# A change to a kernel

A Trainium2 kernel in raw Bass. Each change is traced through the code before it is run; then its result is given, and at the end why.

## The inputs

From the reference program:

~~~python
kernel_name = 'mk_adaln_ffn_d4_seqx_r8_621cd3'
~~~

The reference program's inputs, by name, type and shape:

~~~text
x: float32 [4, 256, 256]
fside_BxSxS_0: float32 [4, 256, 256]
cond_512: float32 [4, 64]
L0_cond_w: float32 [256]
L0_cond_u: float32 [256]
L0_ffn_gate_weight: float32 [128, 256]
L0_ffn_gate_up_proj: float32 [48, 192, 256]
L0_ffn_down_proj: float32 [48, 256, 96]
L0_ffn_old_to_new: int32 [128]
L1_cond_w: float32 [256]
L1_cond_u: float32 [256]
L1_ffn_router_w: float32 [8, 256]
L1_ffn_wg: float32 [8, 256, 176]
L1_ffn_wu: float32 [8, 256, 176]
L1_ffn_wd: float32 [8, 176, 256]
L1_ffn_sg: float32 [256, 352]
L1_ffn_su: float32 [256, 352]
L1_ffn_sd: float32 [352, 256]
L2_cond_w: float32 [256]
L2_cond_u: float32 [256]
L2_ffn_gate_w: float32 [14, 256]
L2_ffn_cls_w: float32 [14, 256]
L2_ffn_extra_scale: float32 [14]
L2_ffn_extra_bias: float32 [14]
L2_ffn_wg: float32 [14, 176, 256]
L2_ffn_wu: float32 [14, 176, 256]
L2_ffn_wd: float32 [14, 256, 176]
L2_ffn_sg: float32 [352, 256]
L2_ffn_su: float32 [352, 256]
L2_ffn_sd: float32 [256, 352]
L3_cond_w: float32 [256]
L3_cond_u: float32 [256]
L3_ffn_gate_weight: float32 [16, 256]
L3_ffn_fc_up_blocks_scale: float32 [16, 16, 128]
L3_ffn_fc_up_global_scale: float32 [1]
L3_ffn_fc_down_blocks_scale: float32 [16, 8, 256]
L3_ffn_fc_down_global_scale: float32 [1]
L3_ffn_fc_up_qweights: int32 [16, 256, 128]
L3_ffn_fc_down_qweights: int32 [16, 128, 256]
~~~

## The kernel

This version passes the check below. Parts that the changes do not touch are left out, as marked.

~~~python
from contextlib import ExitStack
import concourse.bass as bass
from concourse import mybir
P = 128
NB, NT, C = 4, 256, 256
TOK = NB * NT
KT = C // P
HALF = TOK // 2
TT = TOK // P
NL = 4
TD = 64
UNITS = KT * NB
WKV_IN = [(UNITS, 2 * UNITS), (0, 0), (3 * UNITS, UNITS), (0, 0)]
HB = 4
E0, KEPT, TOP0, CAP, I0 = 128, 48, 8, 96, 96
E1, I1, SH1 = 8, 176, 352
E2, I2, SH2 = 14, 176, 352
E3, I3, GROUP = 16, 128, 16
EPS = 1e-20
CH = [KEPT * I0 // P, -(-(E1 * I1 + SH1) // P), (E2 * I2 + SH2) // P, E3]
C0 = [sum(CH[:l]) for l in range(NL)]
S0 = [2 * c for c in C0]
GLU = C0[3]
KG = [2 * KEPT, 2 * (E1 + 1), 2 * (E2 + 1), 2 * E3]
UPC = 2 * KT * P
DN0 = UPC + P
WC = DN0 + C
GW = [E0, E1, 2 * E2, E3]
G0 = [sum(GW[:l]) for l in range(NL)]
NG = P // GROUP
QLOADS = 2 + KT + 1
assert all(c % 2 == 0 for c in CH)
F32, F32R, BF16, I32, U32 = (mybir.dt.float32, mybir.dt.float32r, mybir.dt.bfloat16,
                             mybir.dt.int32, mybir.dt.uint32)
ALU = mybir.AluOpType
ACT = mybir.ActivationFunctionType
AX = mybir.AxisListType.X
# ... lines 38 to 60 stand in the diff
        def sb(name, shape, dt=F32):
            return ctx.enter_context(nc.sbuf_tensor(name, shape, dt))
        def sem(name):
            return ctx.enter_context(nc.semaphore(name))
        x = sb("x", [P, KT, TOK])
        cnd = sb("cnd", [P, KT, TOK])
        c_hi = sb("c_hi", [P, KT, TOK], F32R)
        c_lo = sb("c_lo", [P, KT, TOK], F32R)
        R = sb("R", [P, NL * UNITS, NT])
        fs = sb("fs", [P, UNITS, NT])
# ... lines 71 to 81 left out
        wus = sb("wus", [P, NL, 2, KT])
# ... lines 83 to 91 left out
        act_g = sb("act_g", [P, 2, HALF])
        t = sb("t", [P, 2, HALF])
        h = sb("h", [P, 2, HALF])
        h_hi = sb("h_hi", [P, HB, HALF], F32R)
        h_lo = sb("h_lo", [P, HB, HALF], F32R)
        gws = sb("gws", [P, KT, sum(GW)])
        gates = sb("gates", [P, TOK], F32R)
        lg = sb("lg", [P, TT, E0])
        ex = sb("ex", [P, TT, E0])
# ... lines 101 to 107 stand in the diff
        r8 = sb("r8", [P, 4, TT])
        rcs = sb("rcs", [P, 2, E2])
        gsc = sb("gsc", [P, 2])
        keep_i = sb("keep_i", [P, E0], I32)
        keep = sb("keep", [P, 2, E0])
        o2n_ci = sb("o2n_ci", [P, 1], I32)
        o2n_c = sb("o2n_c", [P, 1])
        remap = sb("remap", [P, 2, 2 * KEPT], F32R)
        ident_s = sb("ident_s", [P, P])
        tri_s = sb("tri_s", [P, P])
        tri16 = sb("tri16", [P, P], BF16)
        ones16 = sb("ones16", [P, P], BF16)
        iota_s = sb("iota_s", [P, E0])
        y_ps = ctx.enter_context(nc.psum_tensor("y_ps", [P, KT, 2, HALF], F32))
        g_ps = ctx.enter_context(nc.psum_tensor("g_ps", [P, 2, HALF], F32))
        u_ps = ctx.enter_context(nc.psum_tensor("u_ps", [P, HALF], F32))
        r_ps = ctx.enter_context(nc.psum_tensor("r_ps", [P, 512], F32))
        in_x, in_fs, in_te, in_wu = sem("in_x"), sem("in_fs"), sem("in_te"), sem("in_wu")
        in_gw, in_rc = sem("in_gw"), sem("in_rc")
        raw_in = [sem("raw_in0"), sem("raw_in1")]
        q_in = [sem("q_in0"), sem("q_in1")]
        up_hi_ready, up_lo_ready, w_deq = sem("up_hi_ready"), sem("up_lo_ready"), sem("w_deq")
        down_hi_ready, down_lo_ready = sem("down_hi_ready"), sem("down_lo_ready")
        w_deq_part, sum_ready = sem("w_deq_part"), sem("sum_ready")
        g_ready, u_ready, gate_ready = sem("g_ready"), sem("u_ready"), sem("gate_ready")
        act_ready, t_ready, h_ready = sem("act_ready"), sem("t_ready"), sem("h_ready")
        h_hi_ready, h_lo_ready, y_done = sem("h_hi_ready"), sem("h_lo_ready"), sem("y_done")
        x_ready, sig_ready, c_ready = sem("x_ready"), sem("sig_ready"), sem("c_ready")
# ... lines 136 to 142 stand in the diff
        dif_ready, scan_ready, num_ready, R_ready = (sem("dif_ready"), sem("scan_ready"),
                                                     sem("num_ready"), sem("R_ready"))
        out_done = sem("out_done")
        block = ctx.enter_context(nc.Block())
# ... lines 147 to 152 stand in the diff
        def _(sp):
            def load_glu(c, slot):
                wait(sp, down_lo_ready, c - 1)
                sp.dma_start(raw[:, slot, :], wglu[bass.ds(c, 1)].rearrange("a p n -> p (a n)")
# ... lines 157 to 161 left out
            sp.dma_start(wus[:, :, :, :].rearrange("p a b c -> p (a b c)"), wu).then_inc(in_wu, 16)
# ... lines 163 to 175 left out
            def load_q(e, slot):
# ... lines 177 to 179 left out
                for k in range(KT + 1):
# ... lines 181 to 183 left out
                    src = src.rearrange("a g n -> (a g) n").unsqueeze(1).to_broadcast([NG, GROUP, n])
# ... lines 185 to 194 left out
            for n, (hf, m) in enumerate(BLOCKS):
                sp.wait_ge(x_ready, (NL - 1) * len(BLOCKS) + n + 1)
                sp.dma_start(out[m, :, hf * HALF:(hf + 1) * HALF], blk(x, hf, m)).then_inc(out_done, 16)
            sp.wait_ge(out_done, 16 * len(BLOCKS))
        @block.tensor
        def _(pe):
            def split_mm(dst, w_at, rhs_hi, rhs_lo, start, stop):
                n = 0
                for slot, cols, k in w_at:
                    for w, r in ((w_hi, rhs_hi), (w_hi, rhs_lo), (w_lo, rhs_hi)):
                        n += 1
                        mm = pe.matmul(dst, w[:, slot, cols], r(k), start=start and n == 1,
# ... lines 207 to 213 stand in the diff
                def hi(kt):
                    return c_hi[:, kt, tok]
                def lo(kt):
# ... lines 217 to 223 stand in the diff
                elif k < 2:
                    pe.wait_ge(h_ready, S0[3])
                else:
                    pe.wait_ge(act_ready, gs - 1)
                split_mm(g_ps[:, par, :], [(slot, col(j), j) for j in range(KT)], hi, lo,
                         True, True).then_inc(g_ready, 1)
                if layer < 3:
                    wait(pe, t_ready, gs)
# ... lines 232 to 249 stand in the diff
                for m in range(KT):
                    mm = split_mm(y_ps[:, m, hf, :], [(slot, slice(DN0 + m * P, DN0 + (m + 1) * P), 0)],
# ... lines 252 to 334 stand in the diff
                if glu:
                    act.wait_ge(raw_in[slot], (c - slot) * 8 + 16)
                    act.activation(w_hi[:, slot, 0:DN0], raw[:, slot, 0:DN0], ACT.Copy
                                   ).then_inc(up_hi_ready, 1)
                else:
                    act.wait_ge(w_deq, c - GLU + 1)
                    act.activation(w_hi[:, slot, 0:C], raw[:, slot, 0:C], ACT.Copy)
                    act.activation(w_hi[0:KG[3], slot, UPC:DN0], raw_sel[:, slot, :], ACT.Copy
                                   ).then_inc(up_hi_ready, 1)
# ... lines 344 to 392 stand in the diff
            act.activation(wexp[:, :, :], wexp[:, :, :], ACT.Exp, scale=-1.0).then_inc(wexp_ready, 1)
            act.wait_ge(kexp_ready, 1)
            act.activation(ek[:, :, :], ek[:, :, :], ACT.Exp).then_inc(kexp_ready, 1)
# ... lines 396 to 428 stand in the diff
            def link(ins):
                count[0] += 1
                ins.then_inc(dve_done, 1)
                dve.wait_ge(dve_done, count[0])
            def scans(q, src_q, buf):
                dec = decay[:, bass.ds(q, 1)].to_broadcast([P, NT])
                for n, (src, rev) in enumerate(((ekv, ekv_rev), (ek, ek_rev))):
                    dve.tensor_tensor_scan(fwd[:, buf, n, :], dec, unit(src, src_q), 0.0, ALU.mult, ALU.add)
                    last = dve.tensor_tensor_scan(bwd[:, buf, n, ::-1], dec, unit(rev, src_q), 0.0,
# ... lines 438 to 445 left out
            def ratio(q, buf):
                dve.wait_ge(R_ready, q * 3 + 2)
                dve.scalar_tensor_tensor(out=unit(R, q), in0=fwd[:, buf, 0, :],
                                         scalar=oscale[:, bass.ds(q, 1)], in1=fwd[:, buf, 1, :],
                                         op0=ALU.mult, op1=ALU.mult).then_inc(R_ready, 1)
                dve.wait_ge(R_ready, q * 3 + 3)
            dve.wait_ge(in_te, 16)
            dve.tensor_reduce(tfs[:, :], te[:, :, :], AX, ALU.add).then_inc(tf_ready, 1)
            dve.wait_ge(in_fs, 16)
            dve.tensor_scalar(ek[:, :, :], fs[:, :, :], 30.0, None, ALU.min).then_inc(kexp_ready, 1)
# ... lines 456 to 464 stand in the diff
            dve.tensor_copy(tri16[:, :], tri_s[:, :])
            dve.memset(ones16[:, :], 1.0)
            dve.tensor_copy(o2n_c[:, :], o2n_ci[:, :])
            link(dve.tensor_copy(keep[:, 0, :], keep_i[:, :]))
# ... lines 469 to 482 left out
            dve.tensor_tensor(decay[:, :].rearrange("p (a b) -> p a b", b=NB),
                              tdec[:, :].unsqueeze(1).to_broadcast(shape),
                              wexp[:, :, :].rearrange("p l k -> p (l k)").unsqueeze(2).to_broadcast(shape),
                              ALU.mult)
# ... lines 487 to 494 stand in the diff
                    ratio(i * 2 + r, r)
            scans(UNITS - 1, UNITS - 1, 1)
# ... lines 497 to 516 stand in the diff
                    ins = dve.max(v8[:, i, :], src[:, i, 0:n])
                link(ins)
                for i in range(TT):
                    ins = dve.max_index(i8[:, i, :], v8[:, i, :], src[:, i, 0:n])
# ... lines 521 to 528 left out
            def parts(g, n, one):
                if one:
                    link(dve.memset(g[:, :, n:n + 1], 1.0))
                    n += 1
                link(dve.tensor_copy(gcat[:, :, 0:n], g[:, :, 0:n]))
                dve.tensor_tensor(gcat[:, :, n:2 * n], g[:, :, 0:n], gcat[:, :, 0:n].bitcast(F32),
                                  ALU.subtract).then_inc(gcat_ready, 1)
# ... lines 536 to 578 stand in the diff
                    link(dve.reciprocal(r8[:, 3, :], r8[:, 1, :]))
                    link(dve.tensor_tensor(ex[:, :, 0:n], ex[:, :, 0:n], spread(r8[:, 3, :], n), ALU.mult))
                    link(dve.tensor_tensor(lg[:, :, 0:n], ex[:, :, 0:n],
                                           rcs[:, 1:2, :].to_broadcast([P, TT, n]), ALU.add))
                    top2(lg, n)
                    link(dve.tensor_tensor(ex[:, :, 0:n], ex[:, :, 0:n],
# ... lines 585 to 601 stand in the diff
                                              in1=r8[:, 2, :], op0=ALU.mult, op1=ALU.add))
                link(dve.reciprocal(r8[:, 3, :], r8[:, 2, :]))
                link(dve.tensor_tensor(ex[:, :, 0:n], ex[:, :, 0:n], spread(r8[:, 3, :], n), ALU.mult))
                parts(ex, n, layer == 1)
            def dequantize(e, slot):
                dve.wait_ge(q_in[slot], (e - slot) * (8 * QLOADS) + 16 * QLOADS)
                dve.wait_ge(down_lo_ready, e + (GLU - 1))
                up, dn = raw[:, slot, 0:C], raw[:, slot, DN0:WC]
                dve.scalar_tensor_tensor(out=up, in0=raw_q[:, slot, 0:C], scalar=-8.0,
                                         in1=raw_s[:, slot, 0:C], op0=ALU.add, op1=ALU.mult)
                dve.scalar_tensor_tensor(out=dn, in0=raw_q[:, slot, C:2 * C], scalar=-8.0,
                                         in1=raw_s[:, slot, C:2 * C], op0=ALU.add, op1=ALU.mult
                                         ).then_inc(w_deq_part, 1)
                dve.wait_ge(w_deq_part, e * 2 + 1)
                dve.tensor_scalar(up, up, gsc[:, 0:1], None, ALU.mult).then_inc(w_deq_part, 1)
                dve.tensor_scalar(dn, dn, gsc[:, 1:2], None, ALU.mult).then_inc(w_deq, 1)
            def weights_lo(slot, cols, hi_sem, lo_sem, c):
                dve.wait_ge(hi_sem, c + 1)
                dve.tensor_tensor(w_lo[:, slot, cols], raw[:, slot, cols],
                                  w_hi[:, slot, cols].bitcast(F32), ALU.subtract).then_inc(lo_sem, 1)
            def wkv(q, k):
                if k == 0:
                    scans(q, q % UNITS, 0)
                if k == 2:
# ... lines 626 to 667 stand in the diff
                return pool.tensor_tensor(dst, src, hi.bitcast(F32), ALU.subtract)
            def wkv_dif(q, src_q, buf):
                e, dv, d = unit(R, q), dif[:, buf, 0, :], dif[:, buf, 1, :]
                pool.tensor_tensor(d, e, unit(ek, src_q), ALU.subtract).then_inc(dif_ready, 1)
                pool.wait_ge(dif_ready, q * 2 + 1)
                pool.tensor_tensor(dv, d, unit(fs, src_q), ALU.mult).then_inc(dif_ready, 1)
# ... lines 674 to 701 left out
                def body(gs, c, k):
                    pool.wait_ge(h_hi_ready, gs + 1)
                    lo_part(h_lo[:, k % HB, :], h[:, k % 2, :], h_hi[:, k % HB, :]).then_inc(h_lo_ready, 1)
# ... lines 705 to 723 left out
    return sels, sel3, np.eye(P, dtype=np.float32), tri, iota
# ... lines 725 to 727 left out
    gate, up = (np.pad(a, ((0, 0), (0, pad))) for a in (gate, up))
    down = np.pad(down, ((0, pad), (0, 0)))
# ... lines 730 to 780 left out
~~~

## The check

Each version is built for the chip and then run in the instruction-level simulator with its race detector on. The run must end, and the outputs must be finite and agree with the reference within bounds. A version can fail by a data race, a semaphore race, a deadlock, NaN or inf, wrong values, a read of memory that it has not written, or a refusal by the build. The simulator fills memory that was never written with NaN and refuses most reads of bytes that still belong to an earlier tile.

## Change 1, to the kernel above

~~~diff
--- before.py
+++ after.py
@@ -38,23 +38,28 @@
 def wait(eng, sem, value):
     if not isinstance(value, int) or value > 0:
         eng.wait_ge(sem, value)
-def steps(eng, layer, body, behind=None):
+def place(layer, k):
+    if k < 4 or k >= 2 * CH[layer] - 4:
+        return k // 4 * 2 + k % 2, k % 4 // 2
+    return k // 2, k % 2
+def steps(eng, layer, body, behind=None, head=4):
     s0, c0, n = S0[layer], C0[layer], 2 * CH[layer]
-    for k in range(4):
-        body(s0 + k, c0 + k // 2, k)
+    for k in range(head):
+        body(s0 + k, c0 + place(layer, k)[0], k)
     q0, units = WKV_IN[layer]
-    split = 1 + (units if behind else 0)
-    if split > 1:
-        with eng.Fori(1, split) as i:
+    first, end = head // 4, n // 4 - 1
+    split = first + (units if behind else 0)
+    if split > first:
+        with eng.Fori(first, split) as i:
             for k in range(4):
-                body(i * 4 + (s0 + k), i * 2 + (c0 + k // 2), k + 4)
-                behind(i + (q0 - 1), k)
-    if split < n // 4 - 1:
-        with eng.Fori(split, n // 4 - 1) as i:
+                body(i * 4 + (s0 + k), i * 2 + (c0 + k // 2), head + k)
+                behind(i + (q0 - first), k)
+    if split < end:
+        with eng.Fori(split, end) as i:
             for k in range(4):
-                body(i * 4 + (s0 + k), i * 2 + (c0 + k // 2), k + 4)
+                body(i * 4 + (s0 + k), i * 2 + (c0 + k // 2), head + k)
     for k in range(n - 4, n):
-        body(s0 + k, c0 + k // 2, k)
+        body(s0 + k, c0 + place(layer, k)[0], k)
 def build(nc, xT, fT, cond, wu, o2n_row, o2n_col, gwT, rconst, gscale, wglu, wq, s_up, s_down, sel3,
           ident, tri, iota, out):
     with ExitStack() as ctx:
@@ -101,7 +106,7 @@
         sel = sb("sel", [P, TT, E0])
         sel16 = sb("sel16", [P, TT, E0], BF16)
         gcat = sb("gcat", [P, TT, E0], F32R)
-        gold = h_hi[:, :, :].rearrange("p (a b) n -> p a (b n)", a=2)
+        gold = h_hi[:, :, :].rearrange("p (a b) n -> p a b n", a=2)
         v8 = sb("v8", [P, TT, 8])
         i8 = sb("i8", [P, TT, 8], U32)
         if8 = sb("if8", [P, TT, 2])
@@ -136,7 +141,7 @@
         c_hi_ready, c_lo_ready = sem("c_hi_ready"), sem("c_lo_ready")
         logits_ready, lgt, rexp, rpe, gcat_ready = (sem("logits_ready"), sem("lgt"), sem("rexp"),
                                                     sem("rpe"), sem("gcat_ready"))
-        turned, gates_ready = sem("turned"), sem("gates_ready")
+        turned, gates_ready, gold_ready = sem("turned"), sem("gates_ready"), sem("gold_ready")
         dve_done, act_done = sem("dve_done"), sem("act_done")
         tf_ready, kexp_ready, ekv_ready = sem("tf_ready"), sem("kexp_ready"), sem("ekv_ready")
         uk_ready, euk_ready, wexp_ready = sem("uk_ready"), sem("euk_ready"), sem("wexp_ready")
@@ -147,6 +152,8 @@
         BLOCKS = [(hf, m) for hf in range(2) for m in range(KT)]
         def blk(tensor, hf, m):
             return tensor[:, m, hf * HALF:(hf + 1) * HALF]
+        def of_half(hf):
+            return slice(hf * TT // 2, (hf + 1) * TT // 2)
         def unit(tensor, q):
             return tensor[:, bass.ds(q, 1), :].rearrange("p a n -> p (a n)")
         @block.sync
@@ -207,7 +214,8 @@
                                        stop=stop and n == 3 * len(w_at), skip_group_check=True)
                 return mm
             def up(layer, gs, c, k):
-                hf, par, slot = k % 2, k % 2, (k // 2) % 2
+                off, hf = place(layer, k)
+                par, slot = k % 2, off % 2
                 tok = slice(hf * HALF, (hf + 1) * HALF)
                 def col(j):
                     return slice(j * P, (j + 1) * P)
@@ -217,7 +225,7 @@
                     return c_lo[:, kt, tok]
                 if hf == 0:
                     pe.wait_ge(up_lo_ready, c + 1)
-                if k < 2:
+                if k in (0, 2):
                     pe.wait_ge(c_lo_ready, 4 * layer + 2 * hf + 2)
                 if layer < 3:
                     wait(pe, h_ready, gs - 1)
@@ -232,18 +240,20 @@
                     split_mm(u_ps[:, :], [(slot, col(KT + j), j) for j in range(KT)], hi, lo,
                              True, True).then_inc(u_ready, 1)
             def gate(layer, gs, c, k):
-                hf, par, slot = k % 2, k % 2, (k // 2) % 2
+                off, hf = place(layer, k)
+                par, slot = k % 2, off % 2
                 tok = slice(hf * HALF, (hf + 1) * HALF)
-                if k < 1:
-                    pe.wait_ge(gates_ready, 2 * layer + 2)
+                if k in (0, 2):
+                    pe.wait_ge(gates_ready, 2 * layer + hf + 1)
                 wait(pe, act_ready, gs + 1)
                 if layer == 3:
                     wait(pe, h_ready, gs)
                 pe.matmul(g_ps[:, par, :] if layer < 3 else u_ps[:, :],
                           w_hi[0:KG[layer], slot, UPC:DN0], gates[0:KG[layer], tok],
                           start=True, stop=True, skip_group_check=True).then_inc(gate_ready, 1)
-            def down(gs, c, k, start):
-                hf, slot = k % 2, (k // 2) % 2
+            def down(layer, gs, c, k):
+                off, hf = place(layer, k)
+                slot, start = off % 2, k in (0, 2)
                 if hf == 0:
                     pe.wait_ge(down_lo_ready, c + 1)
                 pe.wait_ge(h_lo_ready, gs + 1)
@@ -252,83 +262,93 @@
                                   lambda _: h_hi[:, k % HB, :], lambda _: h_lo[:, k % HB, :], start,
                                   False)
                 mm.then_inc(y_done, 1)
-            def logits(layer, dst, tiles, n0):
-                for i in tiles:
-                    for kt in range(KT):
-                        mm = pe.matmul(dst(i), cnd[:, kt, i * P:(i + 1) * P],
-                                       gws[:, kt, G0[layer]:G0[layer] + GW[layer]],
-                                       start=kt == 0, stop=kt == KT - 1, skip_group_check=True)
-                return mm
-            def router(layer):
-                pe.wait_ge(c_ready, 4 * layer + 4)
-                if layer == 0:
+            def logits(layer, hf):
+                pe.wait_ge(c_ready, 4 * layer + 2 * hf + 2)
+                if layer == 0 and hf == 0:
                     pe.wait_ge(in_gw, 16)
                 n = GW[layer]
-                if layer:
-                    logits(layer, lambda i: r_ps[:, i * n:(i + 1) * n], range(TT), 0
-                           ).then_inc(logits_ready, 1)
-                else:
-                    yf = y_ps[:, 0, :, :].rearrange("p a n -> p (a n)")
-                    logits(0, lambda i: yf[:, i * n:(i + 1) * n], range(TT), 0).then_inc(logits_ready, 1)
-            def positions():
-                pos = y_ps[:, 1, :, :].rearrange("p a n -> p (a n)")
-                pe.wait_ge(rpe, 1)
-                for i in range(TT):
+                for i in range(TT)[of_half(hf)]:
+                    o = (i % (TT // 2) if layer == 0 else i) * n
+                    for kt in range(KT):
+                        mm = pe.matmul(y_ps[:, 0, hf if layer == 0 else 0, o:o + n],
+                                       cnd[:, kt, i * P:(i + 1) * P],
+                                       gws[:, kt, G0[layer]:G0[layer] + n],
+                                       start=kt == 0, stop=kt == KT - 1, skip_group_check=True)
+                if layer == 0 or hf == 1:
+                    mm.then_inc(logits_ready, 1)
+            def positions(hf):
+                pe.wait_ge(rpe, hf + 1)
+                for i in range(TT)[of_half(hf)]:
                     for j in range(i + 1):
-                        mm = pe.matmul(pos[:, i * E0:(i + 1) * E0],
-                                       (tri16 if j == i else ones16)[:, :], sel16[:, j, :],
-                                       start=j == 0, stop=j == i, skip_group_check=True)
+                        o = i % (TT // 2) * E0
+                        mm = pe.matmul(y_ps[:, 1, hf, o:o + E0], (tri16 if j == i else ones16)[:, :],
+                                       sel16[:, j, :], start=j == 0, stop=j == i, skip_group_check=True)
                 mm.then_inc(logits_ready, 1)
+            def turn0(hf):
+                pe.wait_ge(gcat_ready, hf + 1)
+                for part, src in enumerate((gcat[:, :, :].bitcast(F32), lg[:, :, :])):
+                    for i in range(TT // 2):
+                        mm = pe.transpose(y_ps[:, part, hf, i * P:(i + 1) * P],
+                                          src[:, hf * (TT // 2) + i, :], ident_s[:, :])
+                mm.then_inc(turned, 1)
+            def renumber(hf):
+                pe.wait_ge(gold_ready, hf * 2 + 2)
+                if hf:
+                    pe.wait_ge(gates_ready, 1)
+                for part in range(2):
+                    mm = pe.matmul(r_ps[0:KG[0], :], remap[:, part, :], gold[:, hf, part, :],
+                                   start=part == 0, stop=part == 1, skip_group_check=True)
+                mm.then_inc(turned, 1)
             def turn(layer):
-                if layer == 0:
-                    yf = y_ps[:, :, :, :].rearrange("p a b n -> p (a b n)")
-                    pe.wait_ge(gcat_ready, 1)
-                    gh = [gcat[:, :, :].bitcast(F32), lg[:, :, :]]
-                    for part in range(2):
-                        for i in range(TT):
-                            mm = pe.transpose(yf[:, part * TOK + i * P:part * TOK + (i + 1) * P],
-                                              gh[part][:, i, :], ident_s[:, :])
-                    mm.then_inc(turned, 1)
-                    pe.wait_ge(rexp, 5)
-                    for hf in range(2):
-                        if hf:
-                            pe.wait_ge(gates_ready, 1)
-                        for part in range(2):
-                            mm = pe.matmul(r_ps[0:KG[0], :], remap[:, part, :],
-                                           gold[:, part, hf * HALF:(hf + 1) * HALF],
-                                           start=part == 0, stop=part == 1, skip_group_check=True)
-                        mm.then_inc(turned, 1)
-                    return
-                pe.wait_ge(gcat_ready, 1 + layer)
+                pe.wait_ge(gcat_ready, 2 + layer)
                 kg = KG[layer]
-                for hf in range(2):
-                    if hf:
-                        pe.wait_ge(gates_ready, 2 * layer + 1)
+                for hf, bank in enumerate((r_ps[0:kg, :], y_ps[0:kg, 0, 1, :])):
                     for i in range(TT // 2):
-                        mm = pe.transpose(r_ps[0:kg, i * P:(i + 1) * P],
+                        mm = pe.transpose(bank[:, i * P:(i + 1) * P],
                                           gcat[:, hf * (TT // 2) + i, 0:kg].bitcast(F32), ident_s[:, :])
                     mm.then_inc(turned, 1)
             pe.wait_ge(in_rc, 7 * 16)
             for layer in range(NL):
-                router(layer)
+                for hf in range(2):
+                    logits(layer, hf)
                 def body(gs, c, k):
-                    if layer < 3:
+                    n = 2 * CH[layer]
+                    if k == 0:
+                        up(layer, gs, c, 0)
+                        if layer == 0:
+                            positions(0)
+                            turn0(0)
+                        up(layer, gs + 1, c + 1, 1)
+                        if layer == 0:
+                            renumber(0)
+                        else:
+                            turn(layer)
+                    elif k == 1 and layer == 0:
+                        gate(layer, gs, c, k)
+                        positions(1)
+                        return
+                    elif k == 2 and layer == 0:
+                        turn0(1)
                         up(layer, gs, c, k)
+                        renumber(1)
+                    elif k >= 2 and layer < 3:
+                        up(layer, gs, c, k)
+                    elif layer == 3 and k < n - 1:
+                        if k < 4 or k >= n - 5:
+                            up(layer, gs + 1, C0[3] + place(3, k + 1)[0], k + 1)
+                        else:
+                            up(layer, gs + 1, c + k % 2, k + 1)
+                    gate(layer, gs, c, k)
+                    if k >= n - 2:
+                        behind = (k - 2, k - 1) if k == n - 2 else (k - 1, k)
                     else:
-                        if k == 0:
-                            up(layer, gs, c, 0)
-                        if k < 2 * CH[3] - 1:
-                            up(layer, gs + 1, c + k % 2, k + 1)
-                    if k == 0:
-                        if layer == 0:
-                            positions()
-                        turn(layer)
-                    gate(layer, gs, c, k)
-                    if k >= 2:
-                        down(gs - 2, c - 1, k - 2, k < 4)
-                steps(pe, layer, body)
-                for k in (2, 3):
-                    down(S0[layer] + 2 * CH[layer] - 4 + k, C0[layer] + CH[layer] - 1, k, False)
+                        behind = (k - 2,) if k >= 2 else ()
+                    for b in behind:
+                        if 8 <= k < n - 4:
+                            down(layer, gs - 2, c - 1, b)
+                        else:
+                            down(layer, gs + (b - k), C0[layer] + place(layer, b)[0], b)
+                steps(pe, layer, body, head=8)
         @block.scalar
         def _(act):
             def up_hi(c, slot, glu):
@@ -344,49 +364,53 @@
             def down_hi(slot):
                 act.activation(w_hi[:, slot, DN0:WC], raw[:, slot, DN0:WC], ACT.Copy
                                ).then_inc(down_hi_ready, 1)
-            def cond_layer(layer):
-                for n, (hf, m) in enumerate(BLOCKS):
+            def sigmoid_x(layer, hf):
+                for m in range(KT):
                     if layer:
-                        act.wait_ge(x_ready, 4 * (layer - 1) + n + 1)
-                    elif n == 0:
+                        act.wait_ge(x_ready, 4 * (layer - 1) + 2 * hf + m + 1)
+                    elif hf == m == 0:
                         act.wait_ge(in_x, 16)
                     act.activation(blk(cnd, hf, m), blk(x, hf, m), ACT.Sigmoid).then_inc(sig_ready, 1)
-                for n, (hf, m) in enumerate(BLOCKS):
-                    act.wait_ge(c_ready, 4 * layer + n + 1)
+            def split_c(layer, hf):
+                for m in range(KT):
+                    act.wait_ge(c_ready, 4 * layer + 2 * hf + m + 1)
                     act.activation(blk(c_hi, hf, m), blk(cnd, hf, m), ACT.Copy).then_inc(c_hi_ready, 1)
             def router_act(layer):
                 n = GW[layer]
+                if layer == 0:
+                    for hf in range(2):
+                        act.wait_ge(lgt, hf + 1)
+                        act.activation(ex[:, of_half(hf), :], lg[:, of_half(hf), :], ACT.Exp
+                                       ).then_inc(rexp, 1)
+                    return
                 if layer == 2:
-                    act.wait_ge(logits_ready, 4)
+                    act.wait_ge(logits_ready, 4 + layer)
                     act.activation(lg[:, :, E2:2 * E2],
-                                   r_ps[:, 0:TT * n].rearrange("p (i e) -> p i e", i=TT)[:, :, E2:2 * E2],
+                                   y_ps[:, 0, 0, 0:TT * n].rearrange("p (i e) -> p i e", i=TT)[:, :, E2:2 * E2],
                                    ACT.Silu).then_inc(rexp, 1)
                     n = E2
                 if layer == 3:
-                    act.wait_ge(lgt, 4)
+                    act.wait_ge(lgt, 5)
                     act.activation(sel[:, :, 0:n], lg[:, :, 0:n], ACT.Exp, scale=-1.0).then_inc(act_done, 1)
                     act.wait_ge(act_done, 2)
                     act.activation(ex[:, :, 0:n], sel[:, :, 0:n], ACT.Ln, bias=1.0).then_inc(rexp, 1)
-                act.wait_ge(lgt, [1, 2, 3, 5][layer])
+                act.wait_ge(lgt, [0, 3, 4, 6][layer])
                 act.activation(ex[:, :, 0:n], lg[:, :, 0:n], ACT.Exp).then_inc(rexp, 1)
-            def turned_copy(layer):
+            def gold_copy(hf):
+                act.wait_ge(turned, 2 * hf + 1)
+                for part in range(2):
+                    act.activation(gold[:, hf, part, :], y_ps[:, part, hf, :], ACT.Copy
+                                   ).then_inc(gold_ready, 1)
+            def gates_copy(layer, hf):
+                act.wait_ge(turned, 2 * hf + 2 if layer == 0 else 3 + 2 * layer + hf)
                 kg = KG[layer]
-                if layer == 0:
-                    yf = y_ps[:, :, :, :].rearrange("p a b n -> p (a b n)")
-                    act.wait_ge(turned, 1)
-                    for part in range(2):
-                        for hf in range(2):
-                            o = part * TOK + hf * HALF
-                            act.activation(gold[:, part, hf * HALF:(hf + 1) * HALF], yf[:, o:o + HALF],
-                                           ACT.Copy).then_inc(rexp, 1)
-                for hf in range(2):
-                    act.wait_ge(turned, 1 + 2 * layer + hf + 1)
-                    act.activation(gates[0:kg, hf * HALF:(hf + 1) * HALF], r_ps[0:kg, :], ACT.Copy
-                                   ).then_inc(gates_ready, 1)
+                bank = r_ps[0:kg, :] if layer == 0 or hf == 0 else y_ps[0:kg, 0, 1, :]
+                act.activation(gates[0:kg, hf * HALF:(hf + 1) * HALF], bank, ACT.Copy
+                               ).then_inc(gates_ready, 1)
             def exp_uk(layer):
                 act.wait_ge(uk_ready, layer + 1)
-                q = slice(layer * UNITS, (layer + 1) * UNITS)
-                act.activation(R[:, q, :], R[:, q, :], ACT.Exp).then_inc(euk_ready, 1)
+                e = R[:, bass.ds(layer * UNITS, UNITS), :]
+                act.activation(e, e, ACT.Exp).then_inc(euk_ready, 1)
             act.wait_ge(in_wu, 16)
             act.activation(wexp[:, :, :], wus[:, :, 0, :], ACT.Exp).then_inc(act_done, 1)
             act.wait_ge(act_done, 1)
@@ -396,33 +420,64 @@
             exp_uk(0)
             act.wait_ge(tf_ready, 1)
             act.activation(tf[:, :], tfs[:, :], ACT.Sigmoid).then_inc(tf_ready, 1)
-            up_hi(0, 0, True)
+            with act.Fori(1, NL) as later:
+                exp_uk(later)
+            for hf in range(2):
+                sigmoid_x(0, hf)
+            for hf in range(2):
+                split_c(0, hf)
             for layer in range(NL):
-                cond_layer(layer)
-                if layer == 0:
-                    for later in range(1, NL):
-                        exp_uk(later)
+                wait(act, gate_ready, S0[layer])
+                for slot in range(2):
+                    up_hi(C0[layer] + slot, slot, layer < 3)
                 router_act(layer)
-                def body(gs, c, k):
+                def silu(gs, k):
                     par = k % 2
-                    if k == 0:
-                        turned_copy(layer)
                     act.wait_ge(g_ready, gs + 1)
                     wait(act, t_ready, gs - 1)
                     act.activation(act_g[:, par, :], g_ps[:, par, :], ACT.Silu if layer < 3 else ACT.Relu
                                    ).then_inc(act_ready, 1)
-                    slot = (k // 2) % 2
-                    last = k == 2 * CH[layer] - 2
-                    if par:
-                        wait(act, y_done, gs - 3)
-                        down_hi(slot)
-                    elif not (last and layer == 3):
-                        wait(act, gate_ready, gs)
-                        up_hi(c + 1, 1 - slot, layer < 2 or (layer == 2 and not last))
+                def body(gs, c, k):
+                    n = 2 * CH[layer]
+                    slot = place(layer, k)[0] % 2
+                    if k == 0:
+                        silu(gs, 0)
+                        if layer == 0:
+                            gold_copy(0)
+                        silu(gs + 1, 1)
+                        gates_copy(layer, 0)
+                        if layer:
+                            gates_copy(layer, 1)
+                    elif k == 2 and layer == 0:
+                        gold_copy(1)
+                        silu(gs, k)
+                        gates_copy(0, 1)
+                    elif k > 1:
+                        silu(gs, k)
+                    if k == 1 or k == 2:
+                        if k == 1:
+                            wait(act, y_done, S0[layer])
+                        down_hi(k - 1)
+                    elif k == 3:
+                        act.wait_ge(gate_ready, gs)
+                        up_hi(C0[layer] + 2, 0, layer < 3)
+                    elif k == n - 4 or (4 <= k < n - 4 and k % 2 == 0):
+                        act.wait_ge(gate_ready, gs)
+                        up_hi(c + 1, 1 - slot, layer < 3)
+                    elif k in (n - 3, n - 2) or 4 <= k < n - 4:
+                        act.wait_ge(y_done, gs - 2)
+                        down_hi(slot if k < n - 4 else k - (n - 3))
+                    elif k == n - 1 and layer < NL - 1:
+                        sigmoid_x(layer + 1, 0)
                     act.wait_ge(h_ready, gs + 1)
                     wait(act, y_done, gs - 3)
-                    act.activation(h_hi[:, k % HB, :], h[:, par, :], ACT.Copy).then_inc(h_hi_ready, 1)
+                    act.activation(h_hi[:, k % HB, :], h[:, k % 2, :], ACT.Copy).then_inc(h_hi_ready, 1)
+                    if k == n - 1 and layer < NL - 1:
+                        split_c(layer + 1, 0)
                 steps(act, layer, body)
+                if layer < NL - 1:
+                    sigmoid_x(layer + 1, 1)
+                    split_c(layer + 1, 1)
         @block.vector
         def _(dve):
             count = [0]
@@ -456,9 +511,9 @@
             dve.wait_ge(in_wu, 16)
             def add_u(layer):
                 for kt in range(KT):
-                    q = layer * UNITS + kt * NB
-                    ins = dve.tensor_scalar(R[:, q:q + NB, :], fs[:, kt * NB:(kt + 1) * NB, :],
-                                            wus[:, layer, 1, kt:kt + 1], 30.0, ALU.add, ALU.min)
+                    u = wus[:, bass.ds(layer, 1), 1, kt:kt + 1].rearrange("p a b -> p (a b)")
+                    ins = dve.tensor_scalar(R[:, bass.ds(layer * UNITS + kt * NB, NB), :],
+                                            fs[:, kt * NB:(kt + 1) * NB, :], u, 30.0, ALU.add, ALU.min)
                 ins.then_inc(uk_ready, 1)
             add_u(0)
             dve.wait_ge(in_rc, 7 * 16)
@@ -487,8 +542,10 @@
             link(dve.tensor_scalar(oscale[:, :].rearrange("p (a b) -> p a b", b=NB),
                                    tf[:, :].unsqueeze(1).to_broadcast(shape), 0.2, 0.8,
                                    ALU.mult, ALU.add))
+            assert UNITS // 2 == NL
             scans(0, 0, 0)
             with dve.Fori(0, UNITS // 2 - 1) as i:
+                add_u(i + 1)
                 for r in range(2):
                     scans(i * 2 + (r + 1), i * 2 + (r + 1), 1 - r)
                     invert(i * 2 + r, r)
@@ -497,20 +554,32 @@
             for q in (UNITS - 2, UNITS - 1):
                 invert(q, q % 2)
                 ratio(q, q % 2)
-            def cond_layer(layer):
-                for n, (hf, m) in enumerate(BLOCKS):
-                    dve.wait_ge(sig_ready, 4 * layer + n + 1)
+            def cond(layer, hf):
+                for m in range(KT):
+                    dve.wait_ge(sig_ready, 4 * layer + 2 * hf + m + 1)
                     q = layer * UNITS + m * NB + hf * NB // 2
                     dve.tensor_tensor(blk(cnd, hf, m), blk(cnd, hf, m),
                                       R[:, q:q + NB // 2, :].rearrange("p a n -> p (a n)"), ALU.mult
                                       ).then_inc(c_ready, 1)
             def spread(v, n):
                 return v.unsqueeze(2).to_broadcast([P, TT, n])
+            def add_y(layer, hf):
+                dve.wait_ge(y_done, S0[layer] + 2 * CH[layer] - 2 + 2 * hf)
+                for m in range(KT):
+                    dve.tensor_tensor(blk(x, hf, m), blk(x, hf, m), y_ps[:, m, hf, :], ALU.add
+                                      ).then_inc(x_ready, 1)
+            def product(layer, gs, k):
+                par = k % 2
+                dve.wait_ge(act_ready, gs + 1)
+                if layer < 3:
+                    dve.wait_ge(u_ready, gs + 1)
+                other = u_ps[:, :] if layer < 3 else act_g[:, par, :]
+                dve.tensor_tensor(t[:, par, :], act_g[:, par, :], other, ALU.mult).then_inc(t_ready, 1)
             def softmax_parts(layer, src, n):
                 link(dve.tensor_reduce(r8[:, 0, :], src, AX, ALU.max))
                 dve.tensor_tensor(lg[:, :, 0:n], src, spread(r8[:, 0, :], n), ALU.subtract
                                   ).then_inc(lgt, 1)
-                dve.wait_ge(rexp, [1, 6, 8, 10][layer])
+                dve.wait_ge(rexp, [0, 3, 5, 7][layer])
                 link(dve.tensor_reduce(r8[:, 1, :], ex[:, :, 0:n], AX, ALU.add))
             def top2(src, n):
                 for i in range(TT):
@@ -536,43 +605,51 @@
             def magnitude(dst, src):
                 return dve.scalar_tensor_tensor(out=dst, in0=src, scalar=-1.0, in1=src, op0=ALU.mult,
                                                 op1=ALU.max)
-            def router0():
-                dve.wait_ge(logits_ready, 1)
-                yl = y_ps[:, 0, :, :].rearrange("p a (i e) -> p (a i) e", e=E0)
-                kb = keep[:, 1:2, :].to_broadcast([P, TT, E0])
-                link(dve.tensor_tensor(lg[:, :, :], yl, kb, ALU.add))
-                link(dve.tensor_reduce(r8[:, 0, :], lg[:, :, :], AX, ALU.max))
-                dve.tensor_tensor(lg[:, :, :], lg[:, :, :], spread(r8[:, 0, :], E0), ALU.subtract
-                                  ).then_inc(lgt, 1)
-                dve.wait_ge(rexp, 1)
-                for i in range(TT):
+            def router0_start(hf):
+                half = of_half(hf)
+                dve.wait_ge(logits_ready, hf + 1)
+                yl = y_ps[:, 0, hf, :].rearrange("p (i e) -> p i e", e=E0)
+                link(dve.tensor_tensor(lg[:, half, :], yl,
+                                       keep[:, 1:2, :].to_broadcast([P, TT // 2, E0]), ALU.add))
+                link(dve.tensor_reduce(r8[:, 0, half], lg[:, half, :], AX, ALU.max))
+                dve.tensor_tensor(lg[:, half, :], lg[:, half, :],
+                                  r8[:, 0, half].unsqueeze(2).to_broadcast([P, TT // 2, E0]),
+                                  ALU.subtract).then_inc(lgt, 1)
+            def router0(hf):
+                half = of_half(hf)
+                dve.wait_ge(rexp, hf + 1)
+                for i in range(TT)[half]:
                     ins = dve.max(v8[:, i, :], ex[:, i, :])
                 link(ins)
-                for i in range(TT):
+                for i in range(TT)[half]:
                     ins = dve.match_replace(lg[:, i, :], v8[:, i, :], ex[:, i, :], -1.0)
                 link(ins)
-                dve.tensor_scalar(sel16[:, :, :], lg[:, :, :], 0.0, None, ALU.is_lt).then_inc(rpe, 1)
-                link(dve.scalar_tensor_tensor(out=ex[:, :, :], in0=lg[:, :, :], scalar=0.0,
-                                              in1=ex[:, :, :], op0=ALU.is_lt, op1=ALU.mult))
-                link(dve.tensor_reduce(r8[:, 2, :], v8[:, :, :], AX, ALU.add))
-                link(dve.reciprocal(r8[:, 3, :], r8[:, 2, :]))
-                link(dve.tensor_tensor(ex[:, :, :], ex[:, :, :], spread(r8[:, 3, :], E0), ALU.mult))
-                dve.wait_ge(logits_ready, 2)
-                yp = y_ps[:, 1, :, :].rearrange("p a (i e) -> p (a i) e", e=E0)
-                link(dve.scalar_tensor_tensor(out=ex[:, :, :], in0=yp, scalar=CAP - 0.5,
-                                              in1=ex[:, :, :], op0=ALU.is_lt, op1=ALU.mult))
-                link(dve.tensor_copy(gcat[:, :, :], ex[:, :, :]))
-                dve.tensor_tensor(lg[:, :, :], ex[:, :, :], gcat[:, :, :].bitcast(F32), ALU.subtract
+                l, e = lg[:, half, :], ex[:, half, :]
+                dve.tensor_scalar(sel16[:, half, :], l, 0.0, None, ALU.is_lt).then_inc(rpe, 1)
+                link(dve.scalar_tensor_tensor(out=e, in0=l, scalar=0.0, in1=e, op0=ALU.is_lt,
+                                              op1=ALU.mult))
+                link(dve.tensor_reduce(r8[:, 2, half], v8[:, half, :], AX, ALU.add))
+                link(dve.reciprocal(r8[:, 3, half], r8[:, 2, half]))
+                link(dve.tensor_tensor(e, e, r8[:, 3, half].unsqueeze(2).to_broadcast([P, TT // 2, E0]),
+                                       ALU.mult))
+                if hf == 0:
+                    product(0, 0, 0)
+                dve.wait_ge(logits_ready, 3 + hf)
+                yp = y_ps[:, 1, hf, :].rearrange("p (i e) -> p i e", e=E0)
+                link(dve.scalar_tensor_tensor(out=e, in0=yp, scalar=CAP - 0.5, in1=e,
+                                              op0=ALU.is_lt, op1=ALU.mult))
+                link(dve.tensor_copy(gcat[:, half, :], e))
+                dve.tensor_tensor(l, e, gcat[:, half, :].bitcast(F32), ALU.subtract
                                   ).then_inc(gcat_ready, 1)
             def router(layer):
                 n = [E0, E1, E2, E3][layer]
-                rp = r_ps[:, 0:TT * GW[layer]].rearrange("p (i e) -> p i e", i=TT)
-                dve.wait_ge(logits_ready, layer + 2)
+                rp = y_ps[:, 0, 0, 0:TT * GW[layer]].rearrange("p (i e) -> p i e", i=TT)
+                dve.wait_ge(logits_ready, 4 + layer)
                 if layer == 1:
                     softmax_parts(1, rp, n)
                     top2(ex, n)
                 elif layer == 2:
-                    dve.wait_ge(rexp, 7)
+                    dve.wait_ge(rexp, 4)
                     link(dve.tensor_tensor(lg[:, :, 0:n], rp[:, :, 0:n], lg[:, :, E2:2 * E2], ALU.mult))
                     link(magnitude(lg[:, :, 0:n], lg[:, :, 0:n]))
                     softmax_parts(2, lg[:, :, 0:n], n)
@@ -585,17 +662,19 @@
                                            rcs[:, 0:1, :].to_broadcast([P, TT, n]), ALU.mult))
                     link(dve.tensor_scalar(ex[:, :, 0:n], ex[:, :, 0:n], 1.0, None, ALU.add))
                     link(dve.tensor_tensor(ex[:, :, 0:n], ex[:, :, 0:n], sel[:, :, 0:n], ALU.mult))
+                    product(layer, S0[layer], 0)
                     parts(ex, n, True)
                     return
                 else:
                     link(dve.tensor_scalar(ex[:, :, 32:32 + n], rp, 0.0, None, ALU.min))
                     link(dve.tensor_copy(lg[:, :, 64:64 + n], rp))
                     magnitude(lg[:, :, 0:n], lg[:, :, 64:64 + n]).then_inc(lgt, 1)
-                    dve.wait_ge(rexp, 9)
+                    dve.wait_ge(rexp, 6)
                     link(dve.tensor_tensor(lg[:, :, 32:32 + n], ex[:, :, 32:32 + n], ex[:, :, 0:n],
                                            ALU.subtract))
                     softmax_parts(3, lg[:, :, 32:32 + n], n)
                     top2(ex, n)
+                product(layer, S0[layer], 0)
                 link(dve.tensor_tensor(ex[:, :, 0:n], ex[:, :, 0:n], sel[:, :, 0:n], ALU.mult))
                 link(dve.tensor_reduce(r8[:, 2, :], ex[:, :, 0:n], AX, ALU.add))
                 link(dve.scalar_tensor_tensor(out=r8[:, 2, :], in0=r8[:, 1, :], scalar=EPS,
@@ -626,42 +705,57 @@
                     invert(q, 0)
                 if k == 3:
                     ratio(q, 0)
-            weights_lo(0, slice(0, UPC), up_hi_ready, up_lo_ready, 0)
+            def up_lo(c, slot, glu):
+                weights_lo(slot, slice(0, UPC if glu else C), up_hi_ready, up_lo_ready, c)
+            def down_lo(c, slot):
+                weights_lo(slot, slice(DN0, WC), down_hi_ready, down_lo_ready, c)
+            for hf in range(2):
+                cond(0, hf)
             for layer in range(NL):
-                cond_layer(layer)
+                for slot in range(2):
+                    up_lo(C0[layer] + slot, slot, layer < 3)
                 if layer == 0:
-                    for later in range(1, NL):
-                        add_u(later)
-                    router0()
+                    for hf in range(2):
+                        router0_start(hf)
+                    router0(0)
+                    router0(1)
                 else:
                     router(layer)
                 def body(gs, c, k):
-                    par, slot, n = k % 2, (k // 2) % 2, 2 * CH[layer]
-                    dve.wait_ge(act_ready, gs + 1)
-                    if layer < 3:
-                        dve.wait_ge(u_ready, gs + 1)
-                        dve.tensor_tensor(t[:, par, :], act_g[:, par, :], u_ps[:, :], ALU.mult
-                                          ).then_inc(t_ready, 1)
-                    else:
-                        dve.tensor_tensor(t[:, par, :], act_g[:, par, :], act_g[:, par, :], ALU.mult
-                                          ).then_inc(t_ready, 1)
+                    n = 2 * CH[layer]
+                    par, slot = k % 2, place(layer, k)[0] % 2
+                    if k == n - 1:
+                        add_y(layer, 0)
+                    if k > 0:
+                        product(layer, gs, k)
                     dve.wait_ge(t_ready, gs + 1)
                     dve.wait_ge(gate_ready, gs + 1)
                     wait(dve, h_lo_ready, gs - 1)
                     gate_ps = g_ps[:, par, :] if layer < 3 else u_ps[:, :]
                     dve.tensor_tensor(h[:, par, :], t[:, par, :], gate_ps, ALU.mult).then_inc(h_ready, 1)
-                    if not par and not (k == n - 2 and layer == 3):
-                        weights_lo(1 - slot, slice(0, UPC if layer < 2 or (layer == 2 and k < n - 2) else C),
-                                   up_hi_ready, up_lo_ready, c + 1)
-                    if par:
-                        weights_lo(slot, slice(DN0, WC), down_hi_ready, down_lo_ready, c)
-                        if (layer == 2 and k >= n - 3) or (layer == 3 and k < n - 4):
+                    loop_step = 4 <= k < n - 4
+                    if k == 3:
+                        up_lo(C0[layer] + 2, 0, layer < 3)
+                    elif k == n - 4 or (loop_step and not par):
+                        up_lo(c + 1, 1 - slot, layer < 3)
+                    elif k in (1, 2):
+                        down_lo(C0[layer] + k - 1, k - 1)
+                        if layer == 3:
+                            dequantize(1 + k, k - 1)
+                    elif k in (n - 3, n - 2) or loop_step:
+                        c_dn = c if loop_step else C0[layer] + CH[layer] - (n - 1 - k)
+                        s_dn = slot if loop_step else k - (n - 3)
+                        down_lo(c_dn, s_dn)
+                        if layer == 2 and not loop_step:
+                            dequantize(s_dn, s_dn)
+                        if layer == 3 and loop_step:
                             dequantize(c + (2 - GLU), slot)
+                    elif k == n - 1 and layer < NL - 1:
+                        cond(layer + 1, 0)
                 steps(dve, layer, body, wkv)
-                for n, (hf, m) in enumerate(BLOCKS):
-                    dve.wait_ge(y_done, S0[layer] + 2 * CH[layer] - 1 + hf)
-                    dve.tensor_tensor(blk(x, hf, m), blk(x, hf, m), y_ps[:, m, hf, :], ALU.add
-                                      ).then_inc(x_ready, 1)
+                add_y(layer, 1)
+                if layer < NL - 1:
+                    cond(layer + 1, 1)
         @block.gpsimd
         def _(pool):
             def lo_part(dst, src, hi):
~~~

### Trace

1. Hunks in order.
   - `place(layer, k)` maps the first four and last four steps to (chunk, half). `steps` gains `head`.
   - `gold` is `h_hi` viewed as four buffers. `gold_ready` and `of_half` are new.
   - PE: `up`, `gate` and `down` take chunk and half from `place`. Layer 0 routing is cut into halves (`logits`, `positions`, `turn0`, `renumber`). Router logits move to `y_ps[:, 0, 0]`, and the second turned half to `y_ps[:, 0, 1]`. Two downs run at each of the last two steps.
   - ACT: `sigmoid_x` and `split_c` per half, two `up_hi` per layer start, new times for `up_hi` and `down_hi`, and `exp_uk` in a `Fori`.
   - DVE: `add_u(i + 1)` in the scan loop, `add_y` and `cond` per half, `product(…, 0)` moved into the routers, `up_lo`, `down_lo` and `dequantize` at new steps.

2. Constants. CH = [36, 14, 22, 16], C0 = [0, 36, 50, 72], S0 = [0, 72, 100, 144], n = 72, 28, 44, 32. All n divide by 4. `place` gives k=0..3 as (0,0),(1,0),(0,1),(1,1); k=4 as (2,0); and n-4..n-1 as (CH-2,0),(CH-1,0),(CH-2,1),(CH-1,1). With `head=8`, first = 2, so gs = s0+8+k at i=2. For n=28 the loop runs i=2..5, steps 8..23, then the tail 24..27. The `behind` argument is `i + (q0 - 1)` for head=4, as before.

3. Does the moved `add_u` reach all layers? The Fori runs i=0..2, so i+1 = 1..3. The scalar operand `wus[:, bass.ds(layer, 1), 1, kt:kt + 1]` folds to [P, 1]. ACT's `exp_uk(later)` waits `uk_ready, layer + 1`, which DVE raises without waiting on any moved ACT work. Closed.

4. Layer 0 counters. `logits_ready` is 1, 2 from logits and 3, 4 from positions. DVE waits `hf + 1` and `3 + hf`. `turned` is 1 (turn0(0)), 2 (renumber(0)), 3, 4. ACT waits `2 * hf + 1` and `2 * hf + 2`. `gcat_ready` is 1, 2. PE's up(1) waits `t_ready` 1, which `product(0, 0, 0)` gives before DVE waits for `logits_ready` 3. That product needs only silu 0 and up(0). No cycle.

5. Does `gold` clash with `h_hi`? `gold[:, hf, part]` is `h_hi` buffer 2·hf+part. ACT writes buffer 0 for h at k=0 after `gates_copy(0, 0)`, which waits for renumber(0). Buffer 2 is written at k=2 after `gates_copy(0, 1)`, which waits `turned` 4. Closed.

6. Do the y_ps banks collide? Turned data for half hf sits in banks (0,hf),(1,hf). The first down, at PE step 2, writes half 0 after `gold_ready` 2. Half 1 is first written at step 4, after `gold_ready` 4. In later layers the logits go to bank (0,0) once `c_ready` 4·layer+2 shows `add_y(layer-1, 0)` complete, while DVE may still read banks (·,1). The Trainium skill's PSUM page puts a collision at one bank and quadrant, and these banks differ. Bank (0,1) in `turn` is written after `c_ready` 4·layer+4. Closed.

7. Later router counters. `logits_ready` is 5, 6, 7 and DVE waits `4 + layer`. `lgt` reaches 3, 4, 5, 6 and ACT waits 3, 4, then 5 and 6. `rexp` is 3; 4, 5; 6, 7 and DVE waits match. `turned` is 5, 6 for layer 1, matching `3 + 2 * layer + hf`. Closed.

8. Weight slots in the tail. PE does downs n-4, n-3 at k=n-2 and n-2, n-1 at k=n-1. `add_y(layer, 0)` waits for n-2 downs, the last being n-3, which is half 0. ACT `down_hi` at n-3 and n-2 waits `y_done, gs - 2`: n-5 and n-4 downs, covering the previous users of slots 0 and 1. `h_hi` waits `y_done, gs - 3`, so buffer k%4 is free. Down n-3 needs `down_lo` of chunk CH-1, done by DVE at k=n-2 after gate(n-2), which PE issued before those downs. Closed.

9. Up weights in layers 0 to 2. `up_lo(C0 + 2)` comes at DVE k=3 after h(3), which waits gate(3). PE needs it in up(4), issued in body 4, after gate(3). At k=n-4 `up_lo(CH-1)` follows gate(n-4), and up(n-3) is in body n-3. Both orders work.

10. Layer 3 differs: PE runs one up ahead. Body k issues `up(layer, gs + 1, C0[3] + place(3, k + 1)[0], k + 1)` and only then `gate(layer, gs, c, k)`. Does up(k+1) ever need weights that DVE makes only after gate(k)?
   - k=0: up(0), up(1), chunks 72 and 73. Both `up_lo` are issued at layer start, so `up_lo_ready` is 74. Passes.
   - k=1, k=2: up(2), up(3) are half 1, with no weight wait. Pass.
   - k=3: `k < 4`, so up(148, 72 + 2, 4). `place(3, 4)` is (2, 0), hf = 0, so `pe.wait_ge(up_lo_ready, c + 1)` waits for 75.
   - DVE step 3: `dve.wait_ge(gate_ready, gs + 1)` is `gate_ready` 148, the increment of layer 3's gate(3). Only afterwards come h(3) and `if k == 3: up_lo(C0[layer] + 2, 0, layer < 3)`, the 75th increment.
   
   PE issues gate(3) after the blocked up(4). Hence PE waits for `up_lo_ready` 75 from DVE, and DVE waits for `gate_ready` 148 from PE.

11. Could another line raise `up_lo_ready` to 75? The only producers are the two calls at each layer start, k==3, k==n-4 and even loop steps. Before layer 3 there are 72, its start gives 74, and steps 1 and 2 run only `down_lo` and `dequantize`. None. ACT is not the obstacle: its `up_hi` at k=3 waits `gate_ready` 147, which gates 0..2 supply. The old order issued `up_lo(c + 1)` at even DVE steps and needed it in the PE body of the odd step after, so it had a full gate of slack.

12. Same test in the middle and at the end. k=5: up(6), chunk 3, whose `up_lo` came at DVE step 4: fine. k=28 (n-4): up(29) is (15, 0), waiting for 88, while DVE issues `up_lo` of chunk 87 only after gate(28). The same cycle would appear again.

13. Ranking. Steps 3 to 9 found no race or wrong count in layers 0 to 2, although pool and SP lines are partly left out. The cycle in step 10 depends on no timing: it is met on every schedule at layer 3, step 3. The forecast is that the run stops there with PE and DVE waiting on each other.

Verdict before the run: it deadlocks (chance of passing: 3 in 100).

### Result

The version deadlocked.

~~~text
DeadlockException: Deadlock detected!
simulate(): machine quiescent with 6 timeline(s) still parked — deadlock:
  Core 0: DVE waits for PE, PE waits for DVE.
  The program has branches, so an instruction said to be still to come may never run.
  Core 0: DVE is stuck at I-3640 (EventSemaphore, just before kernel.py:735): gate_ready (Sem119) is 147 and must be >= 148. PE I-1640 (Matmult, kernel.py:251) would add 1, but comes 8 instructions after I-1631, where PE is stuck; 12 more instructions would add to it.
  Core 0: PE is stuck at I-1631 (EventSemaphore, just before kernel.py:213): up_lo_ready (Sem111) is 74 and must be >= 75. DVE I-3643 (TensorTensor, kernel.py:699) would add 1, but comes 2 instructions after I-3640, where DVE is stuck; 3 more instructions would add to it.
  Core 0: PL is stuck at I-4105 (TensorTensor, kernel.py:762): h_hi_ready (Sem123) is 147 and must be >= 148. ACT I-2474 (Activation, kernel.py:474) would add 1, but comes 1 instruction after I-2473, where ACT is stuck; 8 more instructions would add to it.
  Core 0: ACT is stuck at I-2473 (EventSemaphore, just before kernel.py:474): h_ready (Sem122) is 147 and must be >= 148. DVE I-3641 (TensorTensor, kernel.py:735) would add 1, but comes 1 instruction after I-3640, where DVE is stuck; 8 more instructions would add to it.
  Core 0: SP is stuck at I-4163 (FusedRegOps, just before kernel.py:185): up_hi_ready (Sem110) is 75 and must be >= 76. ACT I-2498 (Activation, kernel.py:362) would add 1, but comes 10 instructions after I-2473, where ACT is stuck; 2 more instructions would add to it.
~~~

## Trying a fix

Steps 10 and 12 found this fault. PE is stuck at up(4) with up_lo_ready 74 of 75; DVE is stuck at step 3 with gate_ready 147 of 148. PL, ACT and SP queue behind them. Gate(3) must precede up(4), and gate(28) must precede up(29); other steps can keep the lead.

~~~diff
--- before.py
+++ after.py
@@ -334,5 +334,5 @@
                     elif k >= 2 and layer < 3:
                         up(layer, gs, c, k)
-                    elif layer == 3 and k < n - 1:
+                    elif layer == 3 and k < n - 1 and k not in (3, n - 4):
                         if k < 4 or k >= n - 5:
                             up(layer, gs + 1, C0[3] + place(3, k + 1)[0], k + 1)
@@ -340,4 +340,6 @@
                             up(layer, gs + 1, c + k % 2, k + 1)
                     gate(layer, gs, c, k)
+                    if layer == 3 and k in (3, n - 4):
+                        up(layer, gs + 1, C0[3] + place(3, k + 1)[0], k + 1)
                     if k >= n - 2:
                         behind = (k - 2, k - 1) if k == n - 2 else (k - 1, k)
~~~

Gate(3) and gate(28) need only silu of their own step and the previous h, so DVE can then raise up_lo_ready to 75 and 88 for the ups behind them. Each up is still issued once, before the next gate, and g_ps remains guarded by act_ready. The remaining risk is a fault in the unrun rest of layer 3, such as the left-out q loads on SP; the printed counts of its last four steps agree. Chance of passing: 86 in 100.

The patched version passed the check.

The pass confirms that the cycle at k=3 is gone and the rest of layer 3 runs; no run tested the k=28 swap alone, and the patched version was not run on a chip. It is a cure that gives up PE's lead over the gate at those two steps. "Gate(3) must precede up(4)" holds only while DVE keeps `up_lo` behind its gate wait: making it earlier there in layer 3 would also serve.

## Why change 1 failed

The deciding rule comes from the code and message: each engine's queue issues past a wait only when the wait is met. So weights for an up issued ahead of a gate must not be made behind a wait for that gate. The former order issued the next `up_lo` at even DVE steps, one gate before PE's early up needed it. A chip would hang too: the Trainium skill's page on debugging hangs names unsatisfiable semaphore waits as a cause (not run).

The trace in hindsight. The forecast was right. Step 10 decided it, and step 11 rightly cleared ACT, since SP's line shows `up_hi_ready` already at 75. Step 12's second cycle at k=28 was never reached by the failing run; the patched version no longer has it, because the swap covers n - 4. The first result settles that PE and DVE came through layers 0 to 2 without a stop. The patched version, which keeps nearly all of the change, settles the race doubts of steps 5, 6 and 8 for the simulator only. Step 13 noted left-out pool and SP lines, on which the finding does not rest.

To carry over. When weight preparation is moved to other steps in a pipeline where one layer issues its next up-projection ahead of the current gate, compare for that layer, at each special step, the count the early matmul waits for with what the producer can raise before its own wait on that gate.
